# Role-routed feed-forward layers around a dense attention and feed-forward core layer

A Trainium2 kernel in raw Bass, and a series of changes to it. Each change is traced through the code, then its result is given.

`route` sorts 64 sequences by role into 10 groups of 8 slots and writes the row tables that later DMAs use. `ffn_layers` runs one job per group and layer: in the first layer Pool gathers a block of `x`, the tensor engine transposes it and multiplies it by the weights of its role, the scalar and vector engines make high and low F32R parts, apply Gelu and take the statistics, and Pool scales the result, except in the last job, and scatters it after the last layer. `core_layer` does attention and a dense feed-forward step on four super blocks of 1024 tokens. Each engine runs its own program, and named semaphores order the hand-overs inside each block. The SBUF buffers of `ffn_layers` and `core_layer` are placed by a local `sb` that rounds a running offset up from `nc.sbuf_base`, or puts a buffer at a given address.

## The inputs

The reference program's inputs, by name, type and shape:

~~~text
x: float32 [64, 64, 512]
itok_B_1_2: int32 [64]
itok_B_17_1546: int32 [64]
_lenS: int32 [64]
L0_cond_W_down: float32 [3, 512, 256]
L0_cond_b_down: float32 [3, 256]
L0_cond_W_up: float32 [3, 256, 512]
L0_cond_b_up: float32 [3, 512]
L0_cond_gamma: float32 [3, 512]
L0_cond_beta: float32 [3, 512]
L1_cond_Wq: float32 [512, 512]
L1_cond_Wk: float32 [512, 512]
L1_cond_Wv: float32 [512, 512]
L1_cond_Wp: float32 [512, 512]
L1_cond_bp: float32 [512]
L1_cond_cW1: float32 [512, 2048]
L1_cond_cb1: float32 [2048]
L1_cond_cW2: float32 [2048, 512]
L1_cond_cb2: float32 [512]
L1_cond_mW1: float32 [1024, 2048]
L1_cond_mb1: float32 [2048]
L1_cond_mW2: float32 [2048, 512]
L1_cond_mb2: float32 [512]
L2_cond_W_down: float32 [3, 512, 256]
L2_cond_b_down: float32 [3, 256]
L2_cond_W_up: float32 [3, 256, 512]
L2_cond_b_up: float32 [3, 512]
L2_cond_gamma: float32 [3, 512]
L2_cond_beta: float32 [3, 512]
L3_cond_W_down: float32 [3, 512, 256]
L3_cond_b_down: float32 [3, 256]
L3_cond_W_up: float32 [3, 256, 512]
L3_cond_b_up: float32 [3, 512]
L3_cond_ln_w: float32 [3, 512]
L3_cond_ln_b: float32 [3, 512]
~~~

## The kernel

This version passes the check below. Parts that the changes do not touch are left out, as marked.

~~~python
from contextlib import ExitStack
import concourse.bass as bass
from concourse import mybir
F32 = mybir.dt.float32
F32R = mybir.dt.float32r
I32 = mybir.dt.int32
ALU = mybir.AluOpType
ACT = mybir.ActivationFunctionType
AX = mybir.AxisListType.X
P = 128
NSEQ = 64
LEN = 64
D = 512
KD = D // P
BN = 256
KB = BN // P
ROLES = 3
HID = 4 * D
CH = HID // D
GS = 8
NG = NSEQ // GS + ROLES - 1
SLOTS = NG * GS
GT = GS * LEN // P
SROWS = LEN // GT
NROWS = NSEQ * SROWS
SB = 4
SBT = NSEQ * LEN // SB
TT = SBT // P
NH = SBT // 512
HT = TT // NH
XP = 4
XT = TT // XP
SEQ_SB = NSEQ // SB
LN_EPS = 1e-5
SCALE = float(D) ** -0.5
WROW = KD * BN + KB * D + KB
def product(pe, out, terms):
    last = None
    for i, ((lh, ll), (rh, rl)) in enumerate(terms):
        pe.matmul(out, lh, rh, start=(i == 0), stop=False)
        pe.matmul(out, lh, rl, start=False, stop=False)
        last = pe.matmul(out, ll, rh, start=False, stop=(i == len(terms) - 1))
    return last
def route(nc, consts, roles, codes, cb2):
    tab_src, tab_dst, tab_row, target_bias, ident = consts
    with ExitStack() as ctx:
        def sb(name, shape, dt=F32):
            return ctx.enter_context(nc.sbuf_tensor(name, shape, dt))
        def sem(name):
            return ctx.enter_context(nc.semaphore(name))
        role_i = sb("role_i", [NSEQ, 1], I32)
        role_f = sb("role_f", [NSEQ, 1])
        role_c = sb("role_c", [NSEQ, 1])
# ... lines 54 to 56 left out
        ones = sb("ones", [NSEQ, NSEQ])
        up_i = sb("up_i", [NSEQ, ROLES], I32)
        up_r = sb("up_r", [NSEQ, ROLES], I32)
        base = sb("base", [NSEQ, ROLES])
        place = sb("place", [NSEQ, ROLES])
        placed = sb("placed", [NSEQ, ROLES])
        slot = sb("slot", [NSEQ, 1])
# ... lines 64 to 73 left out
        role_at = sb("role_at", [1, NG])
        codes_i = sb("codes_i", [P, NSEQ], I32)
        codes_f = sb("codes_f", [P, NSEQ])
        feat = sb("feat", [P, KD])
        cb2_sb = sb("cb2_sb", [P, KD])
        ps_rank = ctx.enter_context(nc.psum_tensor("ps_rank", [NSEQ, 512], F32))
        ps_slot = ctx.enter_context(nc.psum_tensor("ps_slot", [P, 512], F32))
# ... lines 81 to 87 left out
        def _(sp):
            sp.dma_start(role_i[:], roles).then_inc(small_in, 16)
            sp.dma_start(codes_i[:], codes.broadcast_to([P, NSEQ])).then_inc(small_in, 16)
            sp.dma_start(cb2_sb[:], cb2).then_inc(small_in, 16)
        @block.gpsimd
        def _(pool):
            pool.memset(ident[:], 0.0).then_inc(made, 1)
            pool.memset(before[:], 1.0).then_inc(made, 1)
            pool.memset(ones[:], 1.0).then_inc(made, 1)
            pool.iota(iota3[:], pattern=[[1, ROLES]], base=0, channel_multiplier=0,
                      allow_small_or_imprecise_dtypes=True).then_inc(made, 1)
            pool.iota(iota_slot[:], pattern=[[1, SLOTS]], base=0, channel_multiplier=0,
                      allow_small_or_imprecise_dtypes=True).then_inc(made, 1)
            pool.iota(iota_grp[:], pattern=[[GS, NG]], base=0, channel_multiplier=0,
                      allow_small_or_imprecise_dtypes=True).then_inc(made, 1)
            pool.iota(seq_off[:], pattern=[[0, 1]], base=-NSEQ, channel_multiplier=1,
                      allow_small_or_imprecise_dtypes=True).then_inc(made, 1)
            pool.iota(feat[:], pattern=[[P, KD]], base=0, channel_multiplier=1,
                      allow_small_or_imprecise_dtypes=True).then_inc(made, 1)
            pool.iota(slot_rows[:], pattern=[[P, NG]], base=NROWS, channel_multiplier=1,
                      allow_small_or_imprecise_dtypes=True).then_inc(made, 1)
            pool.wait_ge(made, 9)
            pool.affine_select(out=ident[:], in_=ident[:], compare_op=ALU.not_equal, fill=1.0,
                               base=0, pattern=[[-1, P]], channel_multiplier=1).then_inc(made, 1)
            pool.affine_select(out=before[:], in_=before[:], compare_op=ALU.is_gt, fill=0.0,
                               base=0, pattern=[[1, NSEQ]], channel_multiplier=-1).then_inc(made, 1)
        @block.vector
        def _(v):
            steps = [0]
            def step(ins):
                ins.then_inc(dve, 1)
                steps[0] += 1
                v.wait_ge(dve, steps[0])
            v.wait_ge(small_in, 48)
            v.wait_ge(made, 11)
            step(v.tensor_copy(role_f[:], role_i[:]))
            step(v.tensor_scalar(role_c[:], role_f[:], 0.0, float(ROLES - 1), ALU.max, ALU.min))
            step(v.tensor_scalar(onehot[:], iota3[:], role_c[:], None, ALU.is_equal))
            step(v.tensor_copy(codes_f[:], codes_i[:]))
            for m in range(KD):
                step(v.tensor_scalar(target_bias[:, m, :], codes_f[:], feat[:, m:m + 1],
                                     cb2_sb[:, m:m + 1], ALU.is_equal, ALU.add))
            v.wait_ge(ranks, 1)
            step(v.tensor_scalar(up_i[:], ps_rank[:, ROLES:2 * ROLES], float(GS - 1), None, ALU.add))
            step(v.tensor_scalar(up_r[:], up_i[:], -GS, None, ALU.bitwise_and))
            step(v.memset(base[:], 0.0))
            step(v.tensor_copy(base[:, 1:2], up_r[:, 0:1]))
            step(v.tensor_tensor(base[:, 2:3], base[:, 1:2], up_r[:, 1:2], ALU.add))
            step(v.tensor_tensor(place[:], base[:], ps_rank[:, 0:ROLES], ALU.add))
            step(v.tensor_tensor(placed[:], place[:], onehot[:], ALU.mult))
            step(v.reduce_sum(slot[:], placed[:], axis=AX))
            step(v.tensor_scalar(off_slot[:], iota_slot[:], -1.0, seq_off[:], ALU.mult, ALU.add))
            step(v.scalar_tensor_tensor(out=at_slot[:], in0=iota_slot[:], scalar=slot[:], in1=off_slot[:],
                                        op0=ALU.is_equal, op1=ALU.mult))
            step(v.tensor_copy(at_row[:], at_slot[:].rearrange("b (s a) -> b s a", a=1)
                               .broadcast_to([NSEQ, SLOTS, SROWS])))
            assert steps[0] == 19
            step(v.tensor_scalar(past1[:], iota_grp[:], base[0:1, 1:2], None, ALU.is_ge))
            step(v.tensor_scalar(past2[:], iota_grp[:], base[0:1, 2:3], None, ALU.is_ge))
            step(v.tensor_tensor(role_at[:], past1[:], past2[:], ALU.add))
            for layer in range(3):
                step(v.tensor_scalar(tab_row[:, layer * NG:(layer + 1) * NG], role_at[:],
                                     float(ROLES * layer), None, ALU.add))
            v.wait_ge(slots, 1)
            step(v.scalar_tensor_tensor(out=rows[:], in0=ps_slot[:, 0:NG], scalar=float(SROWS),
                                        in1=slot_rows[:], op0=ALU.mult, op1=ALU.add))
            step(v.tensor_copy(tab_dst[:, NG:2 * NG], rows[:]))
            for half in range(2):
                step(v.tensor_scalar(tab_src[:, half * NG:(half + 1) * NG], rows[:], float(NROWS - 1), None, ALU.min))
            step(v.tensor_copy(tab_dst[:, 0:NG], rows[:]))
        @block.tensor
        def _(pe):
            pe.wait_ge(made, 11)
            pe.wait_ge(dve, 3)
            pe.matmul(ps_rank[:, 0:ROLES], before[:], onehot[:], start=True, stop=True)
            pe.matmul(ps_rank[:, ROLES:2 * ROLES], ones[:], onehot[:], start=True, stop=True)\
                .then_inc(ranks, 1)
            pe.wait_ge(dve, 19)
            for n in range(NG):
                last = pe.matmul(ps_slot[:, n:n + 1], at_row[:, n * GS:(n + 1) * GS, :].rearrange("b s r -> b (s r)"),
                                 ones[:, 0:1], start=True, stop=True)
            last.then_inc(slots, 1)
def ffn_layers(nc, tag, consts, layers, src, mid, dst, w_packed, rows_packed, w_raw, fold=None):
    tab_src, tab_dst, tab_row, _, ident = consts
    NL = len(layers)
    NJ = NG * NL
    NX = NG if NL > 1 else 6
    NB = ROLES * NL
    HALF = GT // 2
    with ExitStack() as ctx:
        spare = nc.sbuf_base - 4 * (5 * KD * D + 8)
        place = [(nc.sbuf_base + 127) // 128 * 128]
        def sb(name, shape, dt=F32, at=None):
            size = 1
            for n in shape[1:]:
                size *= n
            if at is None:
                unit = 512 if 4 * size >= 512 else 32
                at = (place[0] + unit - 1) // unit * unit
                place[0] = at + 4 * size
            return nc.alloc_sbuf_tensor_at(f"{tag}_{name}", shape, dt, offset=at)
        def pair(name, shape, dt=F32):
            return [sb(f"{name}{u}", shape, dt) for u in range(2)]
        def sem(name):
            return ctx.enter_context(nc.semaphore(f"{tag}_{name}"))
        IN_SPARE = 5 if NL > 1 else 0
        x = [sb(f"x{i}", [P, GT, D], at=spare + 4 * GT * D * i if i < IN_SPARE else None) for i in range(NX)]
        xT_hi = sb("xT_hi", [P, KD, 512], F32R)
        xT_lo = sb("xT_lo", [P, KD, 512], F32R)
        wd_hi = pair("wd_hi", [P, KD, BN], F32R)
        wd_lo = pair("wd_lo", [P, KD, BN], F32R)
        wu_hi = pair("wu_hi", [P, KB, D], F32R)
        wu_lo = pair("wu_lo", [P, KB, D], F32R)
        h_hi = pair("h_hi", [P, KB, 512], F32R)
        h_lo = pair("h_lo", [P, KB, 512], F32R)
        gain = pair("gain", [P, 2, D])
        up_rows = sb("up_rows", [P, NB * D], F32R)
        raw_rows = sb("raw_rows", [P, NB * D])
        pick = sb("pick", [P, P], F32R)
        src_row = [sb(f"src_row{g}", [P, 1], I32) for g in range(NG)]
        dst_row = [sb(f"dst_row{g}", [P, 1], I32) for g in range(NG)]
        bias_down = pair("bias_down", [P, KB])
        stats = sb("stats", [P, GT, 6])
        mean_var = sb("mean_var", [P, GT, 2])
        var_eps = pair("var_eps", [P, GT])
        neg_mean = pair("neg_mean", [P, GT])
        power = sb("power", [P, GT])
        rstd = pair("rstd", [P, GT])
        shift = pair("shift", [P, GT])
        turned = [ctx.enter_context(nc.psum_tensor(f"{tag}_turned{i}", [P, HALF, KD * P], F32)) for i in range(2)]
        bank_D = [ctx.enter_context(nc.psum_tensor(f"{tag}_down{i}", [P, 512], F32)) for i in range(KB)]
        bank_U = [ctx.enter_context(nc.psum_tensor(f"{tag}_up{i}", [P, 512], F32)) for i in range(2)]
        x_in = [sem(f"x_in{u}") for u in range(2)]
        stored = [sem(f"stored{u}") for u in range(2)]
        w_in = [sem(f"w_in{u}") for u in range(2)]
        gain_in = [sem(f"gain_in{u}") for u in range(2)]
        rows_in = sem("rows_in")
        pick_made = sem("pick_made")
        rows_zeroed = sem("rows_zeroed")
        rows_hi = sem("rows_hi")
        rows_lo = sem("rows_lo")
        row_ready = sem("row_ready")
        out_row_ready = sem("out_row_ready")
        const_ready = sem("const_ready")
        tr_done = sem("tr_done")
        xhi_done = sem("xhi_done")
        xlo_done = sem("xlo_done")
        wdhi_done = sem("wdhi_done")
        wdlo_done = sem("wdlo_done")
        wuhi_done = sem("wuhi_done")
        wulo_done = sem("wulo_done")
        down_done = sem("down_done")
# ... lines 240 to 256 left out
        def _(sp):
            def row_of(j):
                at = layers[j // NG] * NG + j % NG
                return sp.value_load(tab_row[0:1, at:at + 1], min_val=0, max_val=3 * ROLES - 1)
            def load_weights(j):
                if j >= 2:
                    sp.wait_ge(wdhi_done, 2 * (j - 2) + 2)
                    sp.wait_ge(wdlo_done, j - 1)
                    sp.wait_ge(wulo_done, j - 1)
                sp.dma_start(w_raw[j % 2][:], w_packed[bass.ds(row_of(j), 1)].rearrange("a p n -> (a p) n"))\
                  .then_inc(w_in[j % 2], 16)
            def load_gain(j):
                if j >= 2:
                    sp.wait_ge(add_done, 2 * (j - 2) + 2)
                sp.dma_start(gain[j % 2][:].rearrange("p a n -> p (a n)"),
                             rows_packed[bass.ds(row_of(j), 1), 1:3, :].rearrange("r a n -> r (a n)").broadcast_to([P, 2 * D]))\
                  .then_inc(gain_in[j % 2], 16)
            load_weights(0)
            sp.wait_ge(rows_zeroed, 1)
            for p in (0, 32):
                sp.dma_start(raw_rows[p:p + 1, :].rearrange("p (r n) -> p r n", r=NB),
                             rows_packed[layers[0] * ROLES:layers[0] * ROLES + NB, 0:1, :].rearrange("r a n -> a r n"))\
                  .then_inc(rows_in, 16)
            load_weights(1)
            ahead = (1, 2, 3, NJ - 2, NJ - 1)
            for j in range(NJ):
                if j + 2 < NJ:
                    load_weights(j + 2)
                load_gain(j)
                if fold and j in ahead:
                    to, of, loaded = fold[0][ahead.index(j)]
                    sp.dma_start(to, of).then_inc(loaded, 16)
        @block.tensor
        def _(pe):
            def transposes(j):
                if j < NG:
                    pe.wait_ge(x_in[j % 2], 16 * (j // 2 + 1))
                else:
                    pe.wait_ge(add_done, 2 * (j - NG) + 2)
                if j:
                    pe.wait_ge(xlo_done, 2 * j)
                for t in range(GT):
                    for k in range(KD):
                        last = pe.transpose(turned[t // HALF][:, t % HALF, k * P:(k + 1) * P],
                                            x[j % NX][:, t, k * P:(k + 1) * P], ident[:])
                    if t % HALF == HALF - 1:
                        last.then_inc(tr_done, 1)
            def down(j):
                u = j % 2
                pe.wait_ge(xlo_done, 2 * j + 2)
                pe.wait_ge(wdlo_done, j + 1)
                for m in range(KB):
                    if j:
                        pe.wait_ge(hlo_done, KB * (j - 1) + m + 1)
                    ms = slice(m * P, (m + 1) * P)
                    product(pe, bank_D[m][:], [((wd_hi[u][:, k, ms], wd_lo[u][:, k, ms]),
                                                (xT_hi[:, k, :], xT_lo[:, k, :])) for k in range(KD)])\
                        .then_inc(down_done, 1)
            def up(j):
                u = j % 2
                at = layers[j // NG] * NG + j % NG
                row = pe.value_load(tab_row[0:1, at:at + 1], min_val=layers[0] * ROLES, max_val=layers[0] * ROLES + NB - 1)
                own = up_rows[:, bass.ds(row * D - layers[0] * ROLES * D, D)]
                pe.wait_ge(hlo_done, KB * j + KB)
                pe.wait_ge(wulo_done, j + 1)
                if j == 0:
                    pe.wait_ge(rows_lo, 1)
                    pe.wait_ge(pick_made, 2)
                for t in range(GT):
                    if j or t >= 2:
                        pe.wait_ge(y_done, GT * j + t - 1)
                    ts = slice(t * P, (t + 1) * P)
                    pe.matmul(bank_U[t % 2][:], pick[:], own, start=True, stop=False)
                    for k in range(KB):
                        pe.matmul(bank_U[t % 2][:], h_hi[u][:, k, ts], wu_hi[u][:, k, :], start=False, stop=False)
                        pe.matmul(bank_U[t % 2][:], h_hi[u][:, k, ts], wu_lo[u][:, k, :], start=False, stop=False)
                        last = pe.matmul(bank_U[t % 2][:], h_lo[u][:, k, ts], wu_hi[u][:, k, :],
                                         start=False, stop=(k == KB - 1))
                    last.then_inc(up_done, 1)
            def fold_tiles(f, tiles):
                _, pairs, fold_in, raw_in = fold
                left, right = pairs[f]
                pe.wait_ge(fold_in[f], 32)
                for m in tiles:
                    if f:
                        pe.wait_ge(raw_in[0], 16 // KD * (m + 1))
# ... lines 343 to 361 left out
        def _(act):
            def split_down(j):
                u = j % 2
                act.wait_ge(w_in[u], 16 * (j // 2 + 1))
                if j >= 2:
                    act.wait_ge(down_done, KB * (j - 2) + KB)
                act.activation(wd_hi[u][:].rearrange("p k n -> p (k n)"), w_raw[u][:, 0:KD * BN], ACT.Copy).then_inc(wdhi_done, 1)
                act.activation(bias_down[u][:], w_raw[u][:, KD * BN + KB * D:WROW], ACT.Copy).then_inc(wdhi_done, 1)
            def split_up(j):
                u = j % 2
                if j >= 2:
                    act.wait_ge(up_done, GT * (j - 2) + GT)
                act.activation(wu_hi[u][:].rearrange("p k n -> p (k n)"),
                               w_raw[u][:, KD * BN:KD * BN + KB * D], ACT.Copy).then_inc(wuhi_done, 1)
            def transposed_hi(j):
                for i in range(2):
                    act.wait_ge(tr_done, 2 * j + i + 1)
                    cs = slice(i * HALF * P, (i + 1) * HALF * P)
                    act.activation(xT_hi[:, :, cs].rearrange("p k (i t) -> p i k t", i=HALF),
                                   turned[i][:].rearrange("p i (k t) -> p i k t", k=KD), ACT.Copy).then_inc(xhi_done, 1)
            def gelu(j):
                act.wait_ge(wdhi_done, 2 * j + 2)
                for m in range(KB):
                    act.wait_ge(down_done, KB * j + m + 1)
                    act.activation(bank_D[m][:], bank_D[m][:], ACT.Gelu, bias=bias_down[j % 2][:, m:m + 1]).then_inc(gelu_done, 1)
                    act.wait_ge(gelu_done, KB * j + m + 1)
                    act.activation(h_hi[j % 2][:, m, :], bank_D[m][:], ACT.Copy).then_inc(hhi_done, 1)
            def norm(j):
                act.wait_ge(rstd_done, 2 * j + 2)
                for t in range(GT):
                    act.activation(x[j % NX][:, t, :], x[j % NX][:, t, :], ACT.Identity,
                                   scale=rstd[j % 2][:, t:t + 1], bias=shift[j % 2][:, t:t + 1]).then_inc(norm_done, 1)
            def folded(f):
                for m in range(KD):
                    act.wait_ge(fold_mm, KD * f + m + 1)
                    act.activation(w_raw[f][:, m * D:(m + 1) * D], turned[m // HALF][:, m % HALF, :], ACT.Copy)\
                       .then_inc(fold[3][f], 16 // KD)
            split_down(0)
            act.wait_ge(rows_in, 32)
            act.wait_ge(rows_zeroed, 2)
            act.activation(up_rows[0:64, :], raw_rows[0:64, :], ACT.Copy).then_inc(rows_hi, 1)
            transposed_hi(0)
            for j in range(NJ):
                split_up(j)
                gelu(j)
                if j + 1 < NJ:
                    split_down(j + 1)
                    transposed_hi(j + 1)
                if j >= 2:
                    norm(j - 2)
            norm(NJ - 2)
            if fold:
                act.wait_ge(wdlo_done, NJ)
                act.wait_ge(wulo_done, NJ)
                folded(0)
            norm(NJ - 1)
            if fold:
                folded(1)
        @block.vector
        def _(v):
            def split_down(j):
                u = j % 2
                v.wait_ge(wdhi_done, 2 * j + 1)
                v.tensor_tensor(wd_lo[u][:].rearrange("p k n -> p (k n)"), w_raw[u][:, 0:KD * BN],
                                wd_hi[u][:].bitcast(F32).rearrange("p k n -> p (k n)"), ALU.subtract).then_inc(wdlo_done, 1)
            def split_up(j):
                u = j % 2
                v.wait_ge(wuhi_done, j + 1)
                v.tensor_tensor(wu_lo[u][:].rearrange("p k n -> p (k n)"), w_raw[u][:, KD * BN:KD * BN + KB * D],
                                wu_hi[u][:].bitcast(F32).rearrange("p k n -> p (k n)"), ALU.subtract).then_inc(wulo_done, 1)
# ... lines 432 to 438 left out
            def hidden_lo(j, m):
                v.wait_ge(hhi_done, KB * j + m + 1)
                v.tensor_tensor(h_lo[j % 2][:, m, :], bank_D[m][:], h_hi[j % 2][:, m, :].bitcast(F32),
                                ALU.subtract).then_inc(hlo_done, 1)
            def residual(j, t):
                v.wait_ge(up_done, GT * j + t + 1)
                v.tensor_tensor(x[j % NX][:, t, :], bank_U[t % 2][:], x[j % NX][:, t, :], ALU.add).then_inc(y_done, 1)
            def statistics(j, t):
                v.wait_ge(y_done, GT * j + t + 1)
                v.bn_stats(stats[:, t, :], x[j % NX][:, t, :]).then_inc(bn_done, 1)
            def aggregate(j):
                u = j % 2
# ... lines 451 to 459 left out
            v.wait_ge(rows_hi, 1)
            v.tensor_tensor(up_rows[32:33, :], raw_rows[32:33, :], up_rows[32:33, :].bitcast(F32), ALU.subtract)\
             .then_inc(rows_lo, 1)
            for i in range(2):
# ... lines 464 to 491 left out
            for t in range(GT):
                v.wait_ge(norm_done, GT * j + t + 1)
                v.tensor_tensor(x[j % NX][:, t, :], x[j % NX][:, t, :], gain[j % 2][:, 0, :], ALU.mult).then_inc(last_mul, 1)
                if t:
                    v.wait_ge(last_mul, t)
                    v.tensor_tensor(x[j % NX][:, t - 1, :], x[j % NX][:, t - 1, :], gain[j % 2][:, 1, :], ALU.add).then_inc(last_add, 1)
            v.wait_ge(last_mul, GT)
            v.tensor_tensor(x[j % NX][:, GT - 1, :], x[j % NX][:, GT - 1, :], gain[j % 2][:, 1, :], ALU.add).then_inc(last_add, 1)
        @block.gpsimd
        def _(pool):
            def rstd_shift(j):
                u = j % 2
                pool.wait_ge(moments_done, 2 * j + 2)
                pool.tensor_tensor(rstd[u][:], var_eps[u][:], power[:], ALU.pow).then_inc(rstd_done, 1)
                pool.wait_ge(rstd_done, 2 * j + 1)
                pool.tensor_tensor(shift[u][:], neg_mean[u][:], rstd[u][:], ALU.mult).then_inc(rstd_done, 1)
            def gain_shift(j):
                u = j % 2
                pool.wait_ge(gain_in[u], 16 * (j // 2 + 1))
                for i in range(2):
                    ts = slice(i * HALF, (i + 1) * HALF)
                    pool.wait_ge(norm_done, GT * j + (i + 1) * HALF)
                    pool.tensor_tensor(x[j % NX][:, ts, :], x[j % NX][:, ts, :],
                                       gain[u][:, 0:1, :].broadcast_to([P, HALF, D]), ALU.mult).then_inc(mul_done, 1)
                for i in range(2):
                    ts = slice(i * HALF, (i + 1) * HALF)
                    pool.wait_ge(mul_done, 2 * j + i + 1)
                    pool.tensor_tensor(x[j % NX][:, ts, :], x[j % NX][:, ts, :],
                                       gain[u][:, 1:2, :].broadcast_to([P, HALF, D]), ALU.add).then_inc(add_done, 1)
            def gather(j):
                pool.tensor_copy(src_row[j][:], tab_src[:, j:j + 1]).then_inc(row_ready, 1)
                if j >= 2:
                    pool.wait_ge(tr_done, 2 * (j - 2) + 2)
                if j >= NX:
                    pool.wait_ge(stored[j % 2], 16 * ((j - NX) // 2 + 1))
                pool.wait_ge(row_ready, j + 1)
                pool.indirect_dma_start(out=x[j % NX][:].rearrange("p t n -> p (t n)"), out_offset=None, in_=src,
                                        in_offset=bass.IndirectOffsetOnAxis(ap=src_row[j][:], axis=0))\
                    .then_inc(x_in[j % 2], 16)
            def scatter(j):
                g = j % NG
                pool.tensor_copy(dst_row[g][:], tab_dst[:, NG + g:NG + g + 1]).then_inc(out_row_ready, 1)
                if j == NJ - 1:
                    pool.wait_ge(last_add, GT)
                else:
                    pool.wait_ge(add_done, 2 * j + 2)
                pool.wait_ge(out_row_ready, g + 1)
                pool.indirect_dma_start(out=dst, out_offset=bass.IndirectOffsetOnAxis(ap=dst_row[g][:], axis=0),
                                        in_=x[j % NX][:].rearrange("p t n -> p (t n)"), in_offset=None)\
                    .then_inc(stored[g % 2], 16)
            pool.memset(raw_rows[:], 0.0).then_inc(rows_zeroed, 1)
            pool.memset(up_rows[:].bitcast(F32), 0.0).then_inc(rows_zeroed, 1)
            pool.wait_ge(rows_zeroed, 2)
            gather(0)
            gather(1)
            pool.memset(power[:], -0.5).then_inc(const_ready, 1)
            pool.memset(pick[:].bitcast(F32), 0.0).then_inc(const_ready, 1)
            pool.wait_ge(const_ready, 2)
            for i, p in enumerate((0, 32)):
                pool.memset(pick[p:p + 1, :].bitcast(F32), 1.0).then_inc(pick_made, 1)
                pool.wait_ge(pick_made, i + 1)
            for j in range(NJ):
                if j + 2 < NG:
                    gather(j + 2)
                if j >= 2:
                    rstd_shift(j - 2)
                    gain_shift(j - 2)
                    if j - 2 >= NJ - NG:
                        scatter(j - 2)
            rstd_shift(NJ - 2)
            gain_shift(NJ - 2)
            scatter(NJ - 2)
            rstd_shift(NJ - 1)
            scatter(NJ - 1)
            for u in range(2):
                pool.wait_ge(stored[u], 16 * (NG // 2))
def core_layer(nc, consts, early, units_a, units_b, units_c, fold_m, fold_v, bias_cols, src, dst):
    _, _, _, target_bias, ident = consts
    w_rows, first_c, places, raw_in = early
    w_raw = [w[:, 0:KD * D] for w in w_rows]
    NA, NBU, NC = 2 * CH + 1, 2 * CH + 1, CH
    TILES = KD * NH
    HTILES = 2 * CH * TILES
    with ExitStack() as ctx:
        place = [nc.sbuf_base]
        def sb(name, shape, dt=F32, at=None):
            size = 1
            for x in shape[1:]:
                size *= x
            if at is None:
                unit = 512 if 4 * size >= 2048 else 32
                at = (place[0] + unit - 1) // unit * unit
                place[0] = at + 4 * size
                where[name] = at
            return nc.alloc_sbuf_tensor_at(name, shape, dt, offset=at)
        where = {}
        def sem(name):
            return ctx.enter_context(nc.semaphore(name))
        x_tok = sb("x_tok", [P, TT, D])
        base = x_tok[:].rearrange("p t n -> p (t n)")
        cms = base.rearrange("p (k n) -> p k n", k=KD)
        acc = sb("acc", [P, KD, SBT])
        xc_hi = sb("xc_hi", [P, KD, SBT], F32R)
        xc_lo = sb("xc_lo", [P, KD, SBT], F32R)
        o_hi = sb("o_hi", [P, KD, SBT], F32R, at=places["o_hi"])
        o_lo = sb("o_lo", [P, KD, SBT], F32R, at=places["o_lo"])
        h_hi = sb("h_hi", [P, KD, SBT], F32R)
        h_lo = sb("h_lo", [P, KD, SBT], F32R)
        a_hi = h_hi[:].rearrange("p k n -> p (k n)")[:, 0:KD * 512].rearrange("p (k n) -> p k n", k=KD)
        a_lo = h_lo[:].rearrange("p k n -> p (k n)")[:, 0:KD * 512].rearrange("p (k n) -> p k n", k=KD)
        yT = sb("yT", [P, KD, 512], at=where["h_hi"] + 4 * KD * 512)
        stage = sb("stage", [P, TT, D], at=where["h_lo"])
        w_hi = {s: sb(f"w_hi{s}", [P, KD, D], F32R) for s in "ABC"}
        w_lo = {s: sb(f"w_lo{s}", [P, KD, D], F32R, at=places["first_c"] if s == "C" else None) for s in "ABC"}
        g = [sb(f"g{i}", [P, 512]) for i in range(2)]
        probs = sb("probs", [P, HT, P])
# ... lines 608 to 615 left out
        bank = [ctx.enter_context(nc.psum_tensor(f"bank{i}", [P, 512], F32)) for i in range(8)]
        x_in = [sem(f"x_in{i}") for i in range(XP)]
        bias_in = sem("bias_in")
        stored = [sem(f"stored{i}") for i in range(2)]
        hi_done = {s: sem(f"hi_done{s}") for s in "ABC"}
        lo_done = {s: sem(f"lo_done{s}") for s in "ABC"}
        tr_done = sem("tr_done")
        xraw_done = sem("xraw_done")
        xhi_done = sem("xhi_done")
# ... lines 625 to 657 left out
        def settled(eng):
            eng.sem_inc(met, 1)
        def cols(n):
            return slice(n * 512, (n + 1) * 512)
        block = ctx.enter_context(nc.Block())
        @block.sync
        def _(sp):
            def load_a(s, k, unit):
                sp.wait_ge(lo_done["A"], NA * s + k)
                sp.dma_start(w_raw[0], unit).then_inc(raw_in[0], 16)
            def load_bc(s, before_b, before_c, unit):
                sp.wait_ge(lo_done["B"], NBU * s + before_b)
                settled(sp)
                sp.wait_ge(lo_done["C"], NC * s + before_c)
                sp.dma_start(w_raw[1], unit).then_inc(raw_in[1], 16)
            def load_x(s):
                for i in range(XP):
                    sp.dma_start(x_tok[:, i * XT:(i + 1) * XT, :], src[bass.ds(s * SBT + i * XT * P, XT * P), :]
                                 .rearrange("(t p) n -> p t n", p=P)).then_inc(x_in[i], 16)
            sp.dma_start(bias[:], bias_cols).then_inc(bias_in, 16)
            load_x(0)
            for i, to in enumerate((fold_m, fold_v)):
                sp.wait_ge(raw_in[i], 16)
                sp.dma_start(to, w_raw[i]).then_inc(fold_stored, 16)
            sp.wait_ge(fold_stored, 32)
            def super_block(s, more):
                load_a(s, 1, units_a[0])
                load_bc(s, 1, 1, units_b[0])
                for c in range(CH):
                    load_a(s, 2 + c, units_a[1 + c])
                    load_bc(s, 2 + c, 1, units_b[1 + c])
                for c in range(CH):
                    load_a(s, 2 + CH + c, units_a[1 + CH + c] if c < CH - 1 else fold_m)
                    load_bc(s, 2 + CH + c, 1 + c, units_c[(c + 1) % CH])
                    load_bc(s, 2 + CH + c, 2 + c, units_b[1 + CH + c] if c < CH - 1 else fold_v)
                    if more and c == 0:
                        sp.wait_ge(sum_ready, TILES * s + TILES)
                        load_x(s + 1)
                for t in range(TT):
                    sp.wait_ge(fin_done, TT * s + TT + t + 1)
                    sp.dma_start(dst[bass.ds(s * SBT + t * P, P), :], stage[:, t, :]).then_inc(stored[t % 2], 16)
                for i in range(2):
                    sp.wait_ge(stored[i], 8 * TT * s + 8 * TT)
                    settled(sp)
            with sp.Fori(0, SB - 1) as s:
                super_block(s, True)
            super_block(SB - 1, False)
        @block.tensor
        def _(pe):
            def unit_terms(slot, m, hi, lo, n):
                ms = slice(m * P, (m + 1) * P)
                return [((w_hi[slot][:, k, ms], w_lo[slot][:, k, ms]), (hi[:, k, cols(n)], lo[:, k, cols(n)]))
                        for k in range(KD)]
            def super_block(s):
                for t in range(TT):
                    if t % XT == 0:
                        pe.wait_ge(x_in[t // XT], 16 * s + 16)
                    pe.wait_ge(fin_done, TT * s + t + 1)
                    for k in range(KD):
                        last = pe.transpose(bank[t][:, k * P:(k + 1) * P], x_tok[:, t, k * P:(k + 1) * P], ident[:])
                    last.then_inc(tr_done, 1)
                def query(n):
                    pe.wait_ge(xlo_done, TT * s + HT * (n + 1))
                    for m in range(KD):
                        product(pe, bank[m][:], unit_terms("A", m, xc_hi, xc_lo, n)).then_inc(y_mm, 1)
# ... lines 723 to 732 left out
                def turn_probs(n):
                    pe.wait_ge(probs_done, 2 * NH * s + 2 * (n + 1))
                    for i in range(HT):
                        last = pe.transpose(bank[6 + n][:, i * P:(i + 1) * P], probs[:, i, :], ident[:])
                    last.then_inc(pt_mm, 1)
# ... lines 738 to 786 left out
                with pe.Fori(0, CH) as c:
                    pe.wait_ge(lo_done["A"], NA * s + c + 2 + CH)
                    pe.wait_ge(lo_done["C"], NC * s + c + 1)
                    for q in range(4):
                        n, j = q % NH, q // NH
                        for i, ((lh, ll), (rh, rl)) in enumerate(unit_terms("A", j, o_hi, o_lo, n)):
                            pe.matmul(bank[q][:], lh, rh, start=(i == 0), stop=False)
                            pe.matmul(bank[q][:], lh, rl, start=False, stop=False)
                            pe.matmul(bank[q][:], ll, rh, start=False, stop=False)
                    for q in range(4):
                        n, j = q % NH, q // NH
                        if q < NH:
                            pe.wait_ge(clo_done, TILES * s + KD * (n + 1))
                        for i, ((lh, ll), (rh, rl)) in enumerate(unit_terms("C", j, xc_hi, xc_lo, n)):
                            pe.matmul(bank[q][:], lh, rh, start=False, stop=False)
                            pe.matmul(bank[q][:], lh, rl, start=False, stop=False)
# ... lines 803 to 817 left out
        def _(act):
            def split(slot, n_raw, raw=None):
                i = 0 if slot == "A" else 1
                act.wait_ge(raw_in[i], 16 * n_raw)
                act.activation(w_hi[slot][:].rearrange("p k n -> p (k n)"), w_raw[i] if raw is None else raw, ACT.Copy).then_inc(hi_done[slot], 1)
            def super_block(s):
                nb = (NBU + NC) * s
                for t in range(TT):
                    act.wait_ge(tr_done, TT * s + t + 1)
                    tile = bank[t][:].rearrange("p (k t) -> p k t", k=KD)
                    act.activation(acc[:, :, t * P:(t + 1) * P], tile, ACT.Copy).then_inc(xraw_done, 1)
                    act.activation(xc_hi[:, :, t * P:(t + 1) * P], tile, ACT.Copy).then_inc(xhi_done, 1)
                def query(n):
                    for m in range(KD):
                        act.wait_ge(y_mm, TILES * s + KD * n + m + 1)
                        act.activation(yT[:, m, :], bank[m][:], ACT.Copy).then_inc(y_done, 1)
                def softmax(n):
                    act.wait_ge(sub_done, 2 * NH * s + 2 * (n + 1))
                    act.activation(expd[:], expd[:], ACT.Exp, scale=SCALE).then_inc(exp_done, 1)
                def turned(n):
                    act.wait_ge(pt_mm, NH * s + n + 1)
                    act.activation(probsT[:].rearrange("p i t -> p (i t)"), bank[6 + n][:], ACT.Copy).then_inc(pt_done, 1)
# ... lines 840 to 861 left out
                def chunk(c, bias_at):
                    for q in range(TILES):
                        n, j = q % NH, q // NH
                        at = HTILES * s + TILES * c + q + 1
                        act.wait_ge(hid_mm, at)
                        if q >= 2:
                            act.wait_ge(hlo_done, at - 2)
                        settled(act)
                        act.activation(g[q % 2][:], bank[q % 4][:], ACT.Gelu,
                                       bias=bias_at(j)).then_inc(gelu_done, 1)
                        act.wait_ge(gelu_done, at)
                        act.activation(h_hi[:, j, cols(n)], g[q % 2][:], ACT.Copy).then_inc(hhi_done, 1)
                with act.Fori(0, CH) as c:
                    chunk(c, lambda j: cb1[:, bass.ds(c * KD + j, 1)])
                    split("A", NA * s + c + 3)
                    act.wait_ge(out_mm, HTILES * s + TILES * c + TILES)
# ... lines 878 to 882 left out
                with act.Fori(0, CH) as c:
                    chunk(c + CH, lambda j: mb1[:, bass.ds(c * KD + j, 1)])
                    split("A", NA * s + c + 3 + CH)
                    split("C", nb + 2 * c + 4 + CH)
# ... lines 887 to 895 left out
        def _(v):
# ... lines 897 to 901 left out
            def super_block(s):
# ... lines 903 to 906 left out
                def softmax(n):
# ... lines 908 to 910 left out
                    for q in range(2):
                        ps = slice(q * LEN, (q + 1) * LEN)
                        v.reduce_max(row_max[ps, :], tile[ps, :, ps], axis=AX).then_inc(max_done, 1)
                    v.wait_ge(max_done, 2 * at + 2)
                    for q in range(2):
                        ps = slice(q * LEN, (q + 1) * LEN)
                        v.tensor_tensor(expd[ps, :, :], tile[ps, :, ps],
                                        row_max[ps, :].rearrange("p (i a) -> p i a", a=1).broadcast_to([LEN, HT, LEN]),
                                        ALU.subtract).then_inc(sub_done, 1)
                    v.wait_ge(exp_done, at + 1)
                    v.reduce_sum(row_sum[:], expd[:], axis=AX).then_inc(sum_done, 1)
                    v.wait_ge(sum_done, at + 1)
                    v.reciprocal(row_inv[:], row_sum[:]).then_inc(inv_done, 1)
                    v.wait_ge(inv_done, at + 1)
                    for q in range(2):
                        ps = slice(q * LEN, (q + 1) * LEN)
# ... lines 927 to 996 left out
        def _(pool):
            pool.memset(probs[:], 0.0).then_inc(zeroed, 1)
            with pool.Fori(0, SB) as s:
                pool.wait_ge(av_mm, TT * s + TT)
                for m in range(KD):
                    pool.tensor_copy(cms[:, m, :].rearrange("p (b l) -> p b l", l=LEN),
                                     target_bias[:, m, bass.ds(s * SEQ_SB, SEQ_SB)]
                                     .rearrange("p (b a) -> p b a", a=1).broadcast_to([P, SEQ_SB, LEN]))\
                        .then_inc(init_done, 1)
def packed_linear(a):
    import numpy as np
    *lead, rows, n = a.shape
    a = a.reshape(*lead, rows // P, P, n)
    return np.swapaxes(a, -3, -2).reshape(*lead, P, rows // P * n)
def column_tiles(a):
    import numpy as np
    return np.ascontiguousarray(a.reshape(-1, P).T)
def build(nc, x, roles, codes, cb2, wqT, wkT, wvT, wp, w_packed, rows_packed,
          units_a, units_b, units_c, bias_cols, out):
    def scratch(name, shape):
        return nc.dram_tensor(name, shape, F32, kind="Internal").ap()
# ... lines 1018 to 1022 left out
    with ExitStack() as ctx:
        def sb(name, shape, dt=F32):
            return ctx.enter_context(nc.sbuf_tensor(name, shape, dt))
# ... lines 1026 to 1034 left out
        raw_in = [ctx.enter_context(nc.semaphore(f"raw_in{i}")) for i in range(2)]
        fold_in = [ctx.enter_context(nc.semaphore(f"fold_in{i}")) for i in range(2)]
# ... lines 1037 to 1044 left out
def kernel(x, itok_B_1_2, itok_B_17_1546, _lenS,
# ... lines 1046 to 1053 left out
    def both(*arrays):
        return np.concatenate([np.asarray(a) for a in arrays])
# ... lines 1056 to 1082 left out
    for name, a in host.items():
        arrays[f"in_{name}"] = np.ascontiguousarray(a)
        args[name] = nc.dram_tensor(f"in_{name}", a.shape, mybir.dt.from_np(a.dtype), kind="ExternalInput").ap()
    out = nc.dram_tensor("out_rows", (NROWS + NG * P, GT * D), F32, kind="ExternalOutput").ap()
# ... lines 1087 to 1090 left out
~~~

## The check

Each version is built for the chip and then run in the instruction-level simulator with its race detector on. The run must end, and the outputs must be finite and agree with the reference within bounds. A version can fail by a data race (a PSUM bank conflict among them), a semaphore race, a deadlock, NaN or inf, wrong values, a read of memory that it has not written, or a refusal by the build. The simulator fills memory that was never written with NaN and refuses most reads of bytes that still belong to an earlier tile.

## Change 1, to the kernel above

~~~diff
--- before.py
+++ after.py
@@ -182,8 +182,7 @@
             for n in shape[1:]:
                 size *= n
             if at is None:
-                unit = 512 if 4 * size >= 512 else 32
-                at = (place[0] + unit - 1) // unit * unit
+                at = (place[0] + 127) // 128 * 128
                 place[0] = at + 4 * size
             return nc.alloc_sbuf_tensor_at(f"{tag}_{name}", shape, dt, offset=at)
         def pair(name, shape, dt=F32):
@@ -204,8 +203,8 @@
         up_rows = sb("up_rows", [P, NB * D], F32R)
         raw_rows = sb("raw_rows", [P, NB * D])
         pick = sb("pick", [P, P], F32R)
-        src_row = [sb(f"src_row{g}", [P, 1], I32) for g in range(NG)]
-        dst_row = [sb(f"dst_row{g}", [P, 1], I32) for g in range(NG)]
+        src_row = pair("src_row", [P, 1], I32)
+        dst_row = pair("dst_row", [P, 1], I32)
         bias_down = pair("bias_down", [P, KB])
         stats = sb("stats", [P, GT, 6])
         mean_var = sb("mean_var", [P, GT, 2])
@@ -217,8 +216,8 @@
         turned = [ctx.enter_context(nc.psum_tensor(f"{tag}_turned{i}", [P, HALF, KD * P], F32)) for i in range(2)]
         bank_D = [ctx.enter_context(nc.psum_tensor(f"{tag}_down{i}", [P, 512], F32)) for i in range(KB)]
         bank_U = [ctx.enter_context(nc.psum_tensor(f"{tag}_up{i}", [P, 512], F32)) for i in range(2)]
-        x_in = [sem(f"x_in{u}") for u in range(2)]
-        stored = [sem(f"stored{u}") for u in range(2)]
+        x_in = [sem(f"x_in{i}") for i in range(NX)]
+        stored = [sem(f"stored{i}") for i in range(NX)]
         w_in = [sem(f"w_in{u}") for u in range(2)]
         gain_in = [sem(f"gain_in{u}") for u in range(2)]
         rows_in = sem("rows_in")
@@ -290,7 +289,7 @@
         def _(pe):
             def transposes(j):
                 if j < NG:
-                    pe.wait_ge(x_in[j % 2], 16 * (j // 2 + 1))
+                    pe.wait_ge(x_in[j % NX], 16 * (j // NX + 1))
                 else:
                     pe.wait_ge(add_done, 2 * (j - NG) + 2)
                 if j:
@@ -321,7 +320,7 @@
                 pe.wait_ge(wulo_done, j + 1)
                 if j == 0:
                     pe.wait_ge(rows_lo, 1)
-                    pe.wait_ge(pick_made, 2)
+                    pe.wait_ge(pick_made, 3)
                 for t in range(GT):
                     if j or t >= 2:
                         pe.wait_ge(y_done, GT * j + t - 1)
@@ -398,7 +397,6 @@
                        .then_inc(fold[3][f], 16 // KD)
             split_down(0)
             act.wait_ge(rows_in, 32)
-            act.wait_ge(rows_zeroed, 2)
             act.activation(up_rows[0:64, :], raw_rows[0:64, :], ACT.Copy).then_inc(rows_hi, 1)
             transposed_hi(0)
             for j in range(NJ):
@@ -519,37 +517,33 @@
                     pool.tensor_tensor(x[j % NX][:, ts, :], x[j % NX][:, ts, :],
                                        gain[u][:, 1:2, :].broadcast_to([P, HALF, D]), ALU.add).then_inc(add_done, 1)
             def gather(j):
-                pool.tensor_copy(src_row[j][:], tab_src[:, j:j + 1]).then_inc(row_ready, 1)
-                if j >= 2:
-                    pool.wait_ge(tr_done, 2 * (j - 2) + 2)
+                pool.tensor_copy(src_row[j % 2][:], tab_src[:, j:j + 1]).then_inc(row_ready, 1)
                 if j >= NX:
-                    pool.wait_ge(stored[j % 2], 16 * ((j - NX) // 2 + 1))
+                    pool.wait_ge(stored[j % NX], 16 * (j // NX))
                 pool.wait_ge(row_ready, j + 1)
                 pool.indirect_dma_start(out=x[j % NX][:].rearrange("p t n -> p (t n)"), out_offset=None, in_=src,
-                                        in_offset=bass.IndirectOffsetOnAxis(ap=src_row[j][:], axis=0))\
-                    .then_inc(x_in[j % 2], 16)
+                                        in_offset=bass.IndirectOffsetOnAxis(ap=src_row[j % 2][:], axis=0))\
+                    .then_inc(x_in[j % NX], 16)
             def scatter(j):
                 g = j % NG
-                pool.tensor_copy(dst_row[g][:], tab_dst[:, NG + g:NG + g + 1]).then_inc(out_row_ready, 1)
+                pool.tensor_copy(dst_row[g % 2][:], tab_dst[:, NG + g:NG + g + 1]).then_inc(out_row_ready, 1)
                 if j == NJ - 1:
                     pool.wait_ge(last_add, GT)
                 else:
                     pool.wait_ge(add_done, 2 * j + 2)
                 pool.wait_ge(out_row_ready, g + 1)
-                pool.indirect_dma_start(out=dst, out_offset=bass.IndirectOffsetOnAxis(ap=dst_row[g][:], axis=0),
+                pool.indirect_dma_start(out=dst, out_offset=bass.IndirectOffsetOnAxis(ap=dst_row[g % 2][:], axis=0),
                                         in_=x[j % NX][:].rearrange("p t n -> p (t n)"), in_offset=None)\
-                    .then_inc(stored[g % 2], 16)
+                    .then_inc(stored[j % NX], 16)
             pool.memset(raw_rows[:], 0.0).then_inc(rows_zeroed, 1)
-            pool.memset(up_rows[:].bitcast(F32), 0.0).then_inc(rows_zeroed, 1)
-            pool.wait_ge(rows_zeroed, 2)
             gather(0)
             gather(1)
             pool.memset(power[:], -0.5).then_inc(const_ready, 1)
+            pool.memset(up_rows[64:P, :].bitcast(F32), 0.0).then_inc(pick_made, 1)
             pool.memset(pick[:].bitcast(F32), 0.0).then_inc(const_ready, 1)
             pool.wait_ge(const_ready, 2)
-            for i, p in enumerate((0, 32)):
+            for p in (0, 32):
                 pool.memset(pick[p:p + 1, :].bitcast(F32), 1.0).then_inc(pick_made, 1)
-                pool.wait_ge(pick_made, i + 1)
             for j in range(NJ):
                 if j + 2 < NG:
                     gather(j + 2)
@@ -563,8 +557,8 @@
             scatter(NJ - 2)
             rstd_shift(NJ - 1)
             scatter(NJ - 1)
-            for u in range(2):
-                pool.wait_ge(stored[u], 16 * (NG // 2))
+            for i in range(NX):
+                pool.wait_ge(stored[i], 16 * ((NG - 1 - i) // NX + 1))
 def core_layer(nc, consts, early, units_a, units_b, units_c, fold_m, fold_v, bias_cols, src, dst):
     _, _, _, target_bias, ident = consts
     w_rows, first_c, places, raw_in = early
@@ -579,8 +573,7 @@
             for x in shape[1:]:
                 size *= x
             if at is None:
-                unit = 512 if 4 * size >= 2048 else 32
-                at = (place[0] + unit - 1) // unit * unit
+                at = (place[0] + 31) // 32 * 32
                 place[0] = at + 4 * size
                 where[name] = at
             return nc.alloc_sbuf_tensor_at(name, shape, dt, offset=at)
~~~

The change packs SBUF buffers at 128 bytes in `ffn_layers` and 32 in `core_layer`, cuts `src_row` and `dst_row` to pairs, gives `x_in` and `stored` one semaphore per `x` slot, and drops several waits and part of the zeroing. Two things are to be checked: whether each `src_row`/`dst_row` buffer is rewritten only after its previous indirect DMA has read it, and whether `up` reads only finished `up_rows` and `pick`.

`gather(2)` copies into `src_row[0]`, which holds the offsets of `gather(0)`'s indirect DMA. Between the two, Pool waits for `row_ready` 2 and `const_ready` 2, and no Pool line waits for `x_in[0]`. The reuse has no wait on that DMA's own semaphore, but `gather(2)` is issued after the memsets below. `pick_made` gets one increment from `up_rows[64:P]` and two from the rows of `pick`, so the wait for 3 in `up` covers all three writes.

Those writes meet trouble on Pool itself. `pool.memset(power[:], -0.5)` covers 128 partitions. `pool.memset(up_rows[64:P, :].bitcast(F32), 0.0)` follows with no wait, since `pool.wait_ge(const_ready, 2)` comes only after the `pick` memset.

The Trainium skill (GPSIMD Engine Reference) states that each core takes its own sixteen partitions of an instruction and starts the next one while other cores may still be writing. Counted from partition 64, the second memset gives partitions 64 to 79 to core 0; for `power` they belong to core 4. Two unordered cores write the same partitions, though in two different buffers, and the race detector counts that as a data race.

Verdict: it fails with a data race.

Result: the version failed with a data race.

~~~text
RaceCondition: Serialization hazard (Pool instruction with Q7 core 4 writing SBUF partitions 64-79 then Pool instruction with Q7 core 0 writing SBUF partitions 64-79): the earlier instruction is Pool instruction #22 and engine Pool is only synchronized with Pool instructions through #20 when the current instruction issues; two Q7 cores both reading, or both writing, the same 16 SBUF partitions at the same time can corrupt data and hang the Pool engine (seen on trn2 hardware). Make the Pool engine wait for the earlier instruction's completion before it issues the current one.
Earlier instruction:
I-2237 :  PL Memset out=[dt.float32@first_power_211_set:[[4, 128], [1, 4]]] mode=Const constant=3204448256  update:S[first_const_ready]++1
Current instruction:
[cut]
~~~

## Change 2, to the kernel above

~~~diff
--- before.py
+++ after.py
@@ -182,8 +182,7 @@
             for n in shape[1:]:
                 size *= n
             if at is None:
-                unit = 512 if 4 * size >= 512 else 32
-                at = (place[0] + unit - 1) // unit * unit
+                at = (place[0] + 127) // 128 * 128
                 place[0] = at + 4 * size
             return nc.alloc_sbuf_tensor_at(f"{tag}_{name}", shape, dt, offset=at)
         def pair(name, shape, dt=F32):
@@ -579,8 +578,7 @@
             for x in shape[1:]:
                 size *= x
             if at is None:
-                unit = 512 if 4 * size >= 2048 else 32
-                at = (place[0] + unit - 1) // unit * unit
+                at = (place[0] + 31) // 32 * 32
                 place[0] = at + 4 * size
                 where[name] = at
             return nc.alloc_sbuf_tensor_at(name, shape, dt, offset=at)
~~~

The change replaces the size-dependent rounding of buffer offsets with a fixed 128 bytes in `ffn_layers` and a fixed 32 bytes in `core_layer`. Two things are to be checked: whether the buffers of `ffn_layers`, small ones such as `src_row` and `dst_row` included, fit in SBUF without overlap, and whether `yT` and `stage` in `core_layer` lie inside `h_hi` and `h_lo` at the new offsets.

In `ffn_layers` each automatic buffer starts at or above `place[0]`, and `place[0] = at + 4 * size` moves the mark to its end, so no two overlap. The buffers through `pick` are multiples of 512 bytes and pack without gaps. After them come 33 small ones, twenty of them `src_row` and `dst_row`, the largest being `stats` with 96 bytes; at 128 each they take 4224. The large ones sum to 139776 with `NL` 2, so the total is 144000 bytes, and 139904 with `NL` 1. `core_layer` also starts at `nc.sbuf_base`, and its printed automatic buffers from `x_tok` to `probs` need 145408. `ffn_layers` therefore fits in less.

In `core_layer`, `h_hi` and `h_lo` hold `KD * SBT` words, 16384 bytes each. `yT` starts 4 * 4 * 512 = 8192 bytes into `h_hi` and is 8192 long, so it ends at byte 16384. `stage` starts at `where["h_lo"]` and is 8 * 512 * 4 = 16384 long. Both addresses come from `where`, which records the new offsets, so both aliases stay inside.

Verdict: it passes the check.

Result: the version passed the check.

## Change 3, on top of change 2

~~~diff
--- before.py
+++ after.py
@@ -544,11 +544,11 @@
             gather(0)
             gather(1)
             pool.memset(power[:], -0.5).then_inc(const_ready, 1)
+            pool.memset(up_rows[64:P, :].bitcast(F32), 0.0).then_inc(pick_made, 1)
             pool.memset(pick[:].bitcast(F32), 0.0).then_inc(const_ready, 1)
             pool.wait_ge(const_ready, 2)
-            for i, p in enumerate((0, 32)):
+            for p in (0, 32):
                 pool.memset(pick[p:p + 1, :].bitcast(F32), 1.0).then_inc(pick_made, 1)
-                pool.wait_ge(pick_made, i + 1)
             for j in range(NJ):
                 if j + 2 < NG:
                     gather(j + 2)
~~~

The change adds a Pool memset of `up_rows[64:P]` that increments `pick_made`, and removes the wait on `pick_made` after each memset of a `pick` row. Two things are to be checked: whether `pe.wait_ge(pick_made, 2)` in `up` guarantees that rows 0 and 32 of `pick` are both written, and whether the new `up_rows[64:P]` write is complete before `up` reads `own`.

`pick_made` now gets three increments, in Pool's program order: `up_rows[64:P]`, `pick[0:1]`, `pick[32:33]`. `pe.wait_ge(pick_made, 2)` is met by the first two, so this wait alone does not show that row 32 is set. The count cannot reach 2 before Pool has issued the memsets traced below.

The rows of `pick` are written after `pool.wait_ge(const_ready, 2)`, which needs the whole-`pick` memset finished on every core. Each core is strict FIFO, so its share of `up_rows[64:P]` is finished too, and `own` reads complete zeros in rows 64 to 127.

The new memset itself is issued directly behind `pool.memset(power[:], -0.5)`, with no wait between. By the Trainium skill (GPSIMD Engine Reference), consecutive Pool instructions are no barrier between the eight cores. `power` starts at partition 0, so core 4 writes partitions 64 to 79. `up_rows[64:P]` starts at 64, so its first sixteen partitions go to core 0. Core 0 can begin there while core 4 is still writing, and the race detector has two unordered writers on one group of partitions.

Verdict: it fails with a data race.

Result: the version failed with a data race.

~~~text
RaceCondition: Serialization hazard (Pool instruction with Q7 core 4 writing SBUF partitions 64-79 then Pool instruction with Q7 core 0 writing SBUF partitions 64-79): the earlier instruction is Pool instruction #23 and engine Pool is only synchronized with Pool instructions through #21 when the current instruction issues; two Q7 cores both reading, or both writing, the same 16 SBUF partitions at the same time can corrupt data and hang the Pool engine (seen on trn2 hardware). Make the Pool engine wait for the earlier instruction's completion before it issues the current one.
Earlier instruction:
I-2256 :  PL Memset out=[dt.float32@first_power_227_set:[[4, 128], [1, 4]]] mode=Const constant=3204448256  update:S[first_const_ready]++1
Current instruction:
[cut]
~~~

## Change 4, to the kernel above

~~~diff
--- before.py
+++ after.py
@@ -579,8 +579,7 @@
             for x in shape[1:]:
                 size *= x
             if at is None:
-                unit = 512 if 4 * size >= 2048 else 32
-                at = (place[0] + unit - 1) // unit * unit
+                at = (place[0] + 31) // 32 * 32
                 place[0] = at + 4 * size
                 where[name] = at
             return nc.alloc_sbuf_tensor_at(name, shape, dt, offset=at)
~~~

The change rounds every automatically placed buffer of `core_layer` up to 32 bytes, where buffers of 2048 bytes or more were rounded to 512. Two things are to be checked: whether `yT` and `stage`, placed from `where["h_hi"]` and `where["h_lo"]`, stay inside the buffers they alias, and whether each buffer at its new offset is legally aligned and disjoint from `o_hi`, `o_lo` and `w_loC`.

`h_hi` and `h_lo` are [P, 4, 1024] buffers of 4-byte words, 16384 bytes each, and both go through the branch that stores `where[name] = at`. `yT` is placed 4 * 4 * 512 = 8192 bytes past `where["h_hi"]` and is 8192 long, so it fills the second half exactly; `a_hi` uses the first. `stage` is 8 * 512 * 4 = 16384 bytes from `where["h_lo"]`, the size of `h_lo`. Both follow their hosts to any offset.

Every element here is 4 bytes, and the Trainium skill (SBUF — State Buffer) asks that an operand start at a multiple of its element size, which 32 satisfies. The running mark starts at `nc.sbuf_base` and only grows, and rounding to 32 never lands above rounding to 512, so each buffer starts at or below its former offset and never under the base. `o_hi`, `o_lo` and `w_loC` ignore the mark: they sit at addresses from `places`, which the change does not touch, and take 16384, 16384 and 8192 bytes. The old layout, which keeps clear of them, left gaps of less than 512 bytes above `nc.sbuf_base`, so they lie below the base or past its end. The new layout starts at the same base and ends no higher, so it keeps clear of them too.

Verdict: it passes the check.

Result: the version passed the check.
